# A change to a kernel

A Trainium2 kernel in Tile. Each change is traced through the code before it is run; then its result is given, and at the end why.

## The inputs

From the reference program:

~~~python
kernel_name = 'mk_seq_postln_d1_jaxref_r4_6ea376'
~~~

The reference program's inputs, by name, type and shape:

~~~text
L0_attn_x: float32 [1, 4096, 256]
L0_attn_Wqkv_w: float32 [256, 256]
L0_attn_Wqkv_b: float32 [256]
L0_attn_U: float32 [16, 32]
L0_attn_Wo_w: float32 [256, 256]
L0_ffn_w1_w: float32 [1024, 256]
L0_ffn_w1_s: float32 [1024]
L0_ffn_w2_w: float32 [1024, 256]
L0_ffn_w2_s: float32 [1024]
L0_ffn_h1_w: float32 [1024, 1024]
L0_ffn_h1_s: float32 [1024]
L0_ffn_h2_w: float32 [1024, 1024]
L0_ffn_h2_s: float32 [1024]
L0_ffn_w3_w: float32 [256, 1024]
L0_ffn_w3_s: float32 [256]
~~~

## The kernel

This version passes the check below. Parts that the changes do not touch are left out, as marked.

~~~python
from contextlib import ExitStack
import concourse.bass as bass
import concourse.tile as tile
from concourse import mybir
from concourse.bass import ts
from concourse.masks import make_identity
from concourse._compat import with_exitstack
F32 = mybir.dt.float32
F32R = mybir.dt.float32r
I32 = mybir.dt.int32
BF16 = mybir.dt.bfloat16
AF = mybir.ActivationFunctionType
ALU = mybir.AluOpType
AX = mybir.AxisListType
PSUM = bass.MemoryType.PSUM
P = 128
N = 4096
D = 256
H = 16
DK = D // H
HALF = DK // 2
NT = N // P
QB = 512
NQB = N // QB
NKT = N // P
DH = 1024
NC = DH // P
BT = 4
VROW = H * (DK + 1) + 16
ROUND = 12582912.0
LN_EPS = 1e-5
@with_exitstack
def attn_ffn_kernel(
    ctx: ExitStack,
    tc: tile.TileContext,
    x: bass.AP,
    wqkvT: bass.AP,
    bqkv: bass.AP,
    uT: bass.AP,
    woT: bass.AP,
    w1T: bass.AP,
    s1: bass.AP,
    w2T: bass.AP,
    s2: bass.AP,
    h1T: bass.AP,
    hs1: bass.AP,
    h2T: bass.AP,
    hs2: bass.AP,
    w3T: bass.AP,
    s3: bass.AP,
    s3row: bass.AP,
    bias2: bass.AP,
    csq: bass.AP,
    csk: bass.AP,
    blockmask: bass.AP,
    out: bass.AP,
):
    nc = tc.nc
    x_t = x.rearrange("(t p) d -> p t d", p=P)
    out_t = out.rearrange("(t p) d -> p t d", p=P)
    const = ctx.enter_context(tc.tile_pool(name="const", bufs=1))
    stat = ctx.enter_context(tc.tile_pool(name="stat", bufs=4))
    ident = const.tile([P, P], F32, name="ident")
    make_identity(nc, ident)
    identb = const.tile([P, P], BF16, name="identb")
    make_identity(nc, identb)
    ones = const.tile([P, P], F32, name="ones")
    nc.gpsimd.memset(ones, 1.0)
    eps = const.tile([P, 1], F32, name="eps")
    nc.gpsimd.memset(eps, LN_EPS)
    minus_half = const.tile([P, BT], F32, name="minus_half")
    nc.gpsimd.memset(minus_half, -0.5)
    most = const.tile([P, BT, 2], F32, name="most")
    nc.gpsimd.memset(most, 1e-6)
    dram = ctx.enter_context(tc.tile_pool(name="dram", bufs=1, space=bass.MemoryType.DRAM))
    y_dram = [dram.tile([QB, D], F32, name=f"y_dram{b}") for b in range(NQB)]
    q_dram = [dram.tile([H, 2, DK, QB], F32, name=f"q_dram{b}") for b in range(NQB)]
    k_dram = [dram.tile([2, 2, DK, H, N // H], F32, name=f"k_dram{b}") for b in range(NQB)]
    ma_dram = [dram.tile([32, P], F32, name=f"ma_dram{b}") for b in range(2)]
    flag = const.tile([1, 1], I32, name="flag")
    sgn_qkv = const.tile([P, 2, D], BF16, name="sgn_qkv")
    alpha_qkv = const.tile([P, D], F32, name="alpha_qkv")
    sgn_o = const.tile([P, 2, D], BF16, name="sgn_o")
    alpha_o = const.tile([P, D], F32, name="alpha_o")
    total_o = const.tile([P, 1], F32, name="total_o")
    bias_bc = const.tile([P, D], F32, name="bias_bc")
    scales = {}
    for name, src in (("s1", s1), ("s2", s2), ("hs1", hs1), ("hs2", hs2), ("s3", s3)):
        scales[name] = const.tile([P, src.shape[1]], F32, name=f"sc_{name}")
    def magnitudes(w, wabs, bank):
        nc.scalar.activation(wabs, w, AF.Abs)
        ps = bank([P, 512], F32)
        for k in range(2):
            nc.tensor.matmul(
                ps[:, :D], lhsT=ones, rhs=wabs[:, k, :], start=(k == 0), stop=(k == 1)
            )
        return ps
    def signs(w, neg, ps, sgn, alpha):
        tot = stat.tile([P, 1], F32, name="ttot")
        nc.vector.tensor_reduce(tot, ps[:, :D], AX.X, ALU.add)
        th = stat.tile([P, 1], F32, name="tth")
        nc.vector.tensor_scalar(th, tot, 1.0 / (D * D), 0.05, ALU.mult, ALU.mult)
        nth = stat.tile([P, 1], F32, name="tnth")
        nc.vector.tensor_scalar(nth, th, -1.0, None, ALU.mult)
        nc.vector.tensor_scalar(neg, w, nth, None, ALU.is_le)
        nc.vector.scalar_tensor_tensor(sgn, w, th, neg, ALU.is_ge, ALU.subtract)
        nc.vector.tensor_scalar(alpha, ps[:, :D], 1.0 / D, None, ALU.mult)
    def quantize_steps(src, bank, eng, ma7=None):
        held = {}
        def biggest(i):
            tiles = slice(0, BT) if i is None else slice(i, i + 1)
            nc.vector.tensor_reduce(
                most[:, tiles, 0], src[:, tiles], AX.X, ALU.max, apply_absolute_value=True
            )
        def limit():
            held["ma"] = stat.tile([P, BT], F32, name="ma")
            nc.vector.tensor_reduce(held["ma"], most, AX.X, ALU.max)
        def sevenths():
            held["ma7"] = stat.tile([P, BT], F32, name="ma7") if ma7 is None else ma7
            nc.scalar.activation(held["ma7"], held["ma"], AF.Copy, scale=1.0 / 7.0)
        def inverse():
            held["rec"] = stat.tile([P, BT], F32, name="rec")
            nc.vector.reciprocal(held["rec"], held["ma"])
        def integers():
            t = quantp.tile([P, BT, D], F32, name="qtmp")
            rec = held["rec"].unsqueeze(2).broadcast_to([P, BT, D])
            eng.tensor_tensor(t, src, rec, ALU.mult)
            eng.tensor_scalar(t, t, 7.0, ROUND, ALU.mult, ALU.add)
            eng.tensor_scalar(t, t, 1.0, -ROUND, ALU.mult, ALU.add)
            held["q"] = quantp.tile([P, BT, D], BF16, name="qint")
            eng.tensor_scalar(held["q"], t, 7.0, -8.0, ALU.min, ALU.max)
        def transposed():
            pt = bank([P, 2, BT, P], BF16)
            for k in range(2):
                for i in range(BT):
                    nc.tensor.transpose(pt[:, k, i, :], held["q"][:, i, ts(k, P)], identb)
            held["qT"] = quantp.tile([P, 2, BT, P], BF16, name="qT")
            nc.scalar.copy(held["qT"], pt)
        return held, biggest, (limit, sevenths, inverse), integers, transposed
    def project(held, sgn, bank, i0, evacuate):
        ps = bank([P, 512], F32)
        for i in range(i0, i0 + 2):
            for k in range(2):
                nc.tensor.matmul(
                    ps[:, ts(i - i0, D)],
                    lhsT=held["qT"][:, k, i, :],
                    rhs=sgn[:, k, :],
                    start=(k == 0),
                    stop=(k == 1),
                )
        for i in range(i0, i0 + 2):
            evacuate(i, ps[:, ts(i - i0, D)], held["ma7"][:, i : i + 1])
    kpool = ctx.enter_context(tc.tile_pool(name="kpool", bufs=2))
    kprep = ctx.enter_context(tc.tile_pool(name="kprep", bufs=1))
    wpool = ctx.enter_context(tc.tile_pool(name="wpool", bufs=1))
    xpool = ctx.enter_context(tc.tile_pool(name="xpool", bufs=1))
    quantp = ctx.enter_context(tc.tile_pool(name="quantC", bufs=1))
    w1_sb = wpool.tile([P, 2, DH], F32R, name="w1_sb")
    def load_weights(sb, src, k0):
        n = min(sb.shape[1], 2)
        for k in range(0, sb.shape[1], n):
            nc.gpsimd.dma_start(
                out=sb[:, k : k + n, :],
                in_=src[(k0 + k) * P : (k0 + k + n) * P, :].rearrange("(k p) o -> p k o", p=P),
            )
    x_bufs = [xpool.tile([P, BT, D], F32, name=f"xs{i}") for i in range(3)]
    xs = {b: x_bufs[b % 3] for b in range(NT // BT)}
    def load_x(b):
        nc.sync.dma_start(out=xs[b], in_=x_t[:, ts(b, BT), :])
    def layernorm_steps(t, between=False):
        mv = stat.tile([P, BT, 2], F32, name="mv")
        sd = stat.tile([P, BT], F32, name="sd")
        inv = []
        def measure():
            for i in range(BT):
                st = stat.tile([P, 6], F32, name="st")
                nc.vector.bn_stats(st, t[:, i, :])
                nc.vector.bn_aggr(mv[:, i, :], st)
        def root():
            if not between:
                nc.scalar.activation(sd, mv[:, :, 1], AF.Sqrt, bias=eps)
                return
            nc.gpsimd.tensor_scalar(sd, mv[:, :, 1], LN_EPS, None, ALU.add)
            r = stat.tile([P, BT], F32, name="rs")
            nc.gpsimd.tensor_tensor(r, sd, minus_half, ALU.pow)
            for _ in range(2):
                e = stat.tile([P, BT], F32, name="rse")
                nc.gpsimd.tensor_tensor(e, r, r, ALU.mult)
                nc.gpsimd.tensor_tensor(e, e, sd, ALU.mult)
                nc.gpsimd.tensor_scalar(e, e, -0.5, 1.5, ALU.mult, ALU.add)
                nc.gpsimd.tensor_tensor(r, r, e, ALU.mult)
            inv.append(r)
        def scale():
            if between:
                rs = inv.pop()
            else:
                rs = stat.tile([P, BT], F32, name="rs")
                nc.vector.reciprocal(rs, sd)
            for i in range(BT):
                nc.vector.tensor_scalar(
# ... lines 201 to 203 left out
                    rs[:, i : i + 1],
                    ALU.subtract,
                    ALU.mult,
                )
        return measure, root, scale
    def front_steps(b, bank):
        xb = xs[b]
        yb = quantp.tile([P, BT, D], F32, name="yb")
        nc.sync.dma_start(out=yb, in_=y_dram[b].rearrange("(t p) d -> p t d", p=P))
        def evacuate(i, ps, ma7):
            o = quantp.tile([P, D], F32, name="o", bufs=2)
            nc.vector.scalar_tensor_tensor(o, ps, ma7, alpha_o, ALU.mult, ALU.mult)
            nc.gpsimd.tensor_tensor(xb[:, i, :], xb[:, i, :], o, ALU.add)
        held, biggest, measure_y, quantized, transposed = quantize_steps(yb, bank, nc.vector)
        def integers():
            biggest(None)
            for f in measure_y:
                f()
            quantized()
        measure, root, scale = layernorm_steps(xb, b == 0)
        return [
            integers,
            transposed,
            lambda: project(held, sgn_o, bank, 0, evacuate),
            lambda: project(held, sgn_o, bank, 2, evacuate),
            measure,
            root,
            scale,
        ]
    def parts(dst, k, g, split, eng):
        eng(dst[:, k, 0, :], g)
        if split:
            nc.vector.tensor_tensor(dst[:, k, 1, :], g, dst[:, k, 0, :].bitcast(F32), ALU.subtract)
    def transpose_x(b, k, xT, split, bank, eng):
        ps = bank([P, 512], F32)
        for i in range(BT):
            nc.tensor.transpose(ps[:, ts(i, P)], xs[b][:, i, ts(k, P)], ident)
        parts(xT, k, ps, split, eng)
    left = []
    w3_sb = wpool.tile([P, NC, D], F32R, name="w3_sb")
    xTs = {0: w3_sb.rearrange("p (k i a) d -> p k i (a d)", k=2, i=2)}
    last_unit = x_bufs[2].rearrange("p i d -> p (i d)")
    with ExitStack() as actx:
        big = actx.enter_context(tc.tile_pool(name="big", bufs=1))
        rot = actx.enter_context(tc.tile_pool(name="rot", bufs=1))
        v_all = big.tile([P, NT, VROW], F32, name="v_all")
        v_chunk = v_all[:, :, : H * (DK + 1)].rearrange("p t (c e) -> p t c e", e=DK + 1)
        ma_parts = [big.tile([P, 32], F32, name=f"ma_parts{i}") for i in range(2)]
        ma_turned = big.tile([P, 32], F32, name="ma_turned")
        cs_k = big.tile([P, 2, N // H], F32, name="cs_k")
        alpha2 = big.tile([P, 2], F32, name="alpha2")
        bias2_sb = big.tile([P, 2], F32, name="bias2")
        gmat = big.tile([P, P], F32, name="gmat")
        minus = big.tile([P, P], F32R, name="minus")
        m_parts = big.tile([P, 2, 2, 2, BT], F32R, name="m_parts")
        m_turned = big.tile([P, 32], F32, name="m_turned")
        m_rows = [big.tile([P, QB], F32R, name=f"m_rows{i}") for i in range(2)]
        y_raw = [dram.tile([QB, 4, 32], F32, name=f"y_raw{i}") for i in range(2)]
        m_dram = [dram.tile([32, P], F32, name=f"m_dram{i}") for i in range(2)]
        qpool = actx.enter_context(tc.tile_pool(name="qpool", bufs=2))
        ppool = actx.enter_context(tc.tile_pool(name="ppool", bufs=6))
        ps_sc = actx.enter_context(tc.tile_pool(name="ps_sc", bufs=2, space=PSUM))
        ps_av = actx.enter_context(tc.tile_pool(name="ps_av", bufs=1, space=PSUM))
        ps_1 = actx.enter_context(tc.tile_pool(name="ps_1", bufs=3, space=PSUM))
        def bank1(shape, dt):
            return ps_1.tile(shape, dt, name="ps1")
        def load_tables(b):
            cs = rot.tile([P, 2, QB], F32, name="cs_q")
            nc.sync.dma_start(out=cs, in_=csq[:, :, ts(b, QB)])
            return cs
        def set_up():
            nc.sync.dma_start(out=x_bufs[0], in_=x_t[:, ts(0, BT), :])
            tw, wabs, neg = (
                ppool.tile([P, 2, D], F32, name=name, tag="pr") for name in ("tw", "tabs", "tneg")
# ... lines 278 to 280 left out
            small = ppool.tile([P, 2 * QB], F32, name="small", tag="pr")
# ... lines 282 to 297 left out
            start_scales(0, held)
            nc.sync.dma_start(out=x_bufs[1], in_=x_t[:, ts(1, BT), :])
            nc.sync.dma_start(out=bias_bc, in_=bqkv.partition_broadcast(P))
            set_constants()
# ... lines 302 to 325 left out
        def output_weights():
            held = {}
            def load():
                held["w"] = quantp.tile([P, 2, 2, D], F32, name="two", tag="yb")
                nc.sync.dma_start(
                    out=held["w"][:, 0], in_=woT.rearrange("(k p) o -> p k o", p=P)
                )
            def sums():
                ps = magnitudes(held["w"][:, 0], held["w"][:, 1], bank1)
                nc.scalar.activation(
                    alpha_o, ps[:, :D], AF.Copy, scale=1.0 / D, accum_out=total_o
                )
            def steps():
                w, a = held["w"][:, 0], held["w"][:, 1]
                th = stat.tile([P, 1], F32, name="tth")
                nc.gpsimd.tensor_scalar(th, total_o, 1.0 / D, 0.05, ALU.mult, ALU.mult)
                nth = stat.tile([P, 1], F32, name="tnth")
                nc.gpsimd.tensor_scalar(nth, th, -1.0, None, ALU.mult)
                nc.gpsimd.tensor_scalar(a, w, nth, None, ALU.is_le)
                nc.gpsimd.tensor_scalar(w, w, th, None, ALU.is_ge)
                nc.gpsimd.tensor_tensor(sgn_o, w, a, ALU.subtract)
            return load, sums, steps
        pick = kpool.tile([P, N], F32R, name="kT")
# ... lines 349 to 369 left out
        def set_constants():
            nc.gpsimd.memset(minus.bitcast(F32), -1.0)
            nc.gpsimd.memset(m_parts.bitcast(F32), 0.0)
            for i in range(2):
                nc.scalar.activation(
                    m_rows[i].rearrange("p (k q) -> p k q", q=P),
                    ident.unsqueeze(1).broadcast_to([P, BT, P]),
                    AF.Copy,
                    scale=0.0,
                )
            nc.gpsimd.memset(v_chunk[:, :, :, DK : DK + 1], 1.0)
            nc.gpsimd.memset(v_all[:, :, H * (DK + 1) :], 0.0)
        def start_scales(b, held):
            nc.vector.transpose(ma_turned, ma_parts[b % 2])
            rows = ma_dram[b % 2]
            nc.sync.dma_start(out=rows.rearrange("r (b c) -> b r c", b=4), in_=ma_turned)
            held["scale"] = rot.tile([P, QB], F32, name="scale")
            nc.sync.dma_start(
                out=held["scale"],
                in_=rows[:BT].rearrange("t p -> (t p)").unsqueeze(0).broadcast_to([P, QB]),
            )
        def even_odd(b, held, o):
            if not o:
                held["eo"] = kprep.tile([P, 2, QB], F32, name="eo", tag="kr")
            x = held["eo"][:, o]
            ps = bank1([P, QB], F32)
            for k in range(2):
                nc.tensor.matmul(
                    ps,
                    lhsT=sgn_qkv[:, k, o::2],
                    rhs=held["qT"][:, k].rearrange("p t q -> p (t q)"),
                    start=(k == 0),
                    stop=(k == 1),
                )
            if b:
                nc.scalar.activation(x, ps, AF.Copy, scale=alpha2[:, o : o + 1])
                nc.gpsimd.tensor_tensor(x, x, held["scale"], ALU.mult)
                nc.gpsimd.tensor_scalar(x, x, bias2_sb[:, o : o + 1], None, ALU.add)
            else:
                nc.vector.scalar_tensor_tensor(
# ... lines 410 to 412 left out
        def two(key):
            return [rot.tile([P, 2, QB], F32, name=f"{key}{i}") for i in range(2)]
        def queries(b, held):
            t, u = two("rot")
            eng, copies = (nc.gpsimd, nc.gpsimd.tensor_copy) if b else (nc.vector, nc.scalar.copy)
            c, s = (held["cs"][:, i].unsqueeze(1).broadcast_to([P, 2, QB]) for i in range(2))
            eng.tensor_tensor(t, held["eo"], c, ALU.mult)
            eng.tensor_tensor(u, held["eo"], s, ALU.mult)
            eng.tensor_tensor(t[:, 0], t[:, 0], u[:, 1], ALU.subtract)
            eng.tensor_tensor(u[:, 0], u[:, 0], t[:, 1], ALU.add)
            q = kprep.tile([P, 4, 2, QB], F32R, name="qk", tag="kn")
            held["parts"] = q
            for h, x in enumerate((t[:, 0], u[:, 0])):
                copies(q[:, h, 0], x)
                eng.tensor_tensor(q[:, h, 1], x, q[:, h, 0].bitcast(F32), ALU.subtract)
        def store_queries(b, held):
            for h in range(2):
                for i in range(2):
                    nc.sync.dma_start(
                        out=q_dram[b][:, i, ts(h, HALF)],
                        in_=held["parts"][:, h, i].bitcast(F32),
                    )
        def rotate_keys(b, held, eng):
            if b:
                t, u = two("rot")
            else:
                t, u = (ppool.tile([P, 2, QB], F32, name="rk", tag="pr") for i in range(2))
# ... lines 440 to 443 left out
            eng.tensor_tensor(u.rearrange(by_head, j=2), eo, s, ALU.mult)
            eng.tensor_tensor(t[:, 0], t[:, 0], u[:, 1], ALU.subtract)
            eng.tensor_tensor(u[:, 0], u[:, 0], t[:, 1], ALU.add)
            held["halves"] = t[:, 0], u[:, 0]
        def regroup_keys(held):
            held["keys"] = kprep.tile([P, 2, QB], F32, name="keys", tag="krT")
            for x in range(2):
                for h in range(2):
                    nc.sync.dma_start(
                        out=held["keys"][64 * h : 64 * h + 64, x],
                        in_=held["halves"][h][64 * x : 64 * x + 64],
                    )
        def times_g(b, held, x):
            ps = bank1([P, QB], F32)
            nc.tensor.matmul(ps, lhsT=gmat, rhs=held["keys"][:, x], start=True, stop=True)
            high, low = (held["parts"][:, 2 + x, i] for i in range(2))
            nc.scalar.copy(high, ps)
            nc.vector.tensor_tensor(low, ps, high.bitcast(F32), ALU.subtract)
        def place_queries(held, qT):
            ps = bank1([P, QB], F32)
            for n in range(4):
                h, i = divmod(n, 2)
                nc.tensor.matmul(
                    ps,
                    lhsT=pick_q[:, h, i],
                    rhs=held["parts"][:, h, i],
                    start=(n == 0),
                    stop=(n == 3),
                )
            nc.scalar.copy(qT, ps)
        def place_keys(held, kT, g):
            ps = bank1([P, QB], F32)
            for k in range(2):
                x, c = divmod(2 * g + k, 8)
                for n in range(4):
                    j, i = divmod(n, 2)
                    o = 80 - 64 * j - DK * i
                    nc.tensor.matmul(
                        ps[:, ts(k, N // H)],
                        lhsT=pick_k[:, c, o : o + P],
                        rhs=held["parts"][:, 2 + x, i, ts(j, N // H)],
                        start=(n == 0),
                        stop=(n == 3),
                    )
            nc.scalar.copy(kT[:, ts(g, QB)], ps)
        def store_keys(b, held, x):
            for i in range(2):
                for j in range(2):
                    nc.sync.dma_start(
                        out=k_dram[b][j, i, :, ts(x, 8)].rearrange("e c n -> c e n"),
                        in_=held["parts"][:, 2 + x, i, ts(j, N // H)].bitcast(F32),
                    )
        def load_keys(pair, kT, j, d):
            row = 64 * j + 32 * d
            nc.sync.dma_start(
                out=kT[row : row + 32].bitcast(F32),
                in_=k_dram[pair][j].rearrange("i e c n -> (i e) (c n)"),
            )
        def load_queries(u):
            pair, qb = divmod(u, NQB)
            qTs[u] = qpool.tile([P, QB], F32R, name="qT", bufs=3)
            for j in range(2):
                for i in range(2):
                    row = 64 * j + 2 * DK * i
                    nc.sync.dma_start(
                        out=qTs[u][row : row + 2 * DK, :].bitcast(F32),
                        in_=q_dram[qb][2 * pair + j, i].unsqueeze(0).broadcast_to([2, DK, QB]),
                    )
        def natural(b, held, i0):
            def evacuate(i, ps, ma7):
                v = v_chunk[:, b * BT + i, :, :DK]
                ps, scale, bias = (
                    x.rearrange("p (c e) -> p c e", e=DK) for x in (ps, alpha_qkv, bias_bc)
                )
                nc.scalar.activation(v, ps, AF.Copy, scale=ma7)
                def rest():
                    nc.gpsimd.tensor_tensor(v, v, scale, ALU.mult)
                    nc.gpsimd.tensor_tensor(v, v, bias, ALU.add)
                held.setdefault("rest", []).append(rest)
            project(held, sgn_qkv, bank1, i0, evacuate)
        NU = (H // 2) * NQB
        LAG = NKT + 8
        AVLAG = 4
        kTs, qTs, mxs, ms, avs, probs = {}, {}, {}, {}, {}, {}
        yas, yts, y4s, ys = {}, {}, {}, {}
        todo = {}
        def at(step, f):
            todo.setdefault(step, []).append(f)
        def largest(s):
            u, i = divmod(s, NKT)
            qt, ck = divmod(i, NKT // BT) if u else divmod(i, BT)[::-1]
            if i == 0:
                mxs[u] = stat.tile([P, BT, 2, NKT // BT], F32, name="mx")
            both = ps_sc.tile([P, 2, QB], F32, name="sc") if s < LAG else None
            ps = [
                ps_1.tile([P, 512], F32, name="ps1") if both is None else both[:, j]
                for j in range(2)
            ]
            for j in range(2):
                rows = slice(64 * j, 64 * j + 64)
                nc.tensor.matmul(
                    ps[j],
                    lhsT=qTs[u][rows, ts(qt, P)],
                    rhs=kTs[u // NQB][rows, ts(ck, 512)],
                    start=True,
                    stop=True,
                )
            if both is not None:
                nc.vector.tensor_reduce(mxs[u][:, qt, :, ck], both, AX.X, ALU.max)
            else:
# ... lines 554 to 557 left out
            if i == NKT - 1:
                m = stat.tile([P, 2, BT], F32, name="m")
                nc.vector.tensor_reduce(
                    m, mxs.pop(u).rearrange("p t j c -> p j t c"), AX.X, ALU.max
                )
                ms[u] = m
        def largest_parts(u):
            parts, m = m_parts[:, 0], ms.pop(u)
            nc.scalar.copy(parts[:, :, 0, :], m)
            nc.gpsimd.tensor_tensor(
                parts[:, :, 1, :], m, parts[:, :, 0, :].bitcast(F32), ALU.subtract
            )
        def largest_rows(u):
            nc.vector.transpose(
                m_turned, m_parts.bitcast(F32).rearrange("p a j k t -> p (a j k t)")
            )
            rows = m_dram[u % 2]
            nc.sync.dma_start(out=rows.rearrange("r (b c) -> b r c", b=4), in_=m_turned)
            rows = rows[: 4 * BT].rearrange("(j k t) c -> j k (t c)", j=2, k=2)
            for j in range(2):
                nc.sync.dma_start(
                    out=m_rows[u % 2][64 * j : 64 * j + 2, :].bitcast(F32), in_=rows[j]
                )
        def weights(s):
            u, kt = divmod(s, NKT)
            ps = ps_sc.tile([P, 2, QB], F32, name="sc")
            for first in (True, False):
                for j in range(2):
                    rows = slice(64 * j, 64 * j + 64)
                    nc.tensor.matmul(
                        ps[:, j, :],
                        lhsT=minus[rows, :] if first else kTs[u // NQB][rows, ts(kt, P)],
                        rhs=m_rows[u % 2][rows, :] if first else qTs[u][rows, :],
                        start=first,
                        stop=not first,
                    )
            pr = ppool.tile([P, 2, QB], F32, name="pr")
            nc.scalar.activation(pr, ps, AF.Exp)
            probs[s] = pr
        def values(s):
            u, kt = divmod(s, NKT)
            pair = u // NQB
            if kt == 0:
                avs[u] = ps_av.tile([P, QB], F32, name="av")
# ... lines 602 to 615 left out
        def finish(u):
            if u < NU - 1:
                yas[u] = qpool.tile([P, QB], F32, name="ya", bufs=1)
            else:
                yas[u] = last_unit[:, :QB]
            nc.scalar.copy(yas[u], avs.pop(u))
            if u < NU - 1:
                yts[u] = qpool.tile([P, QB], F32, name="yt", bufs=1)
        def turn_last():
            yas[NU - 1] = last_unit[:, :QB]
            yts[NU - 1] = quantp.tile([P, BT * D], F32, name="yt", tag="qtmp")[:, :QB]
            for i in range(8):
                turn(NU - 1, i)
            gather(NU - 1)
        def turn(u, i):
            nc.vector.transpose(yts[u][:, ts(i, 64)], yas[u][:, ts(i, 64)])
        def gather(u):
            del yas[u]
            raw = y_raw[u % 2]
            yt = yts.pop(u).rearrange("p (b e) -> p b e", e=32)
            for strip in range(4):
                nc.sync.dma_start(
# ... lines 638 to 640 left out
            if u < NU - 1:
                y4s[u] = qpool.tile([P, BT, 2, 2, 32], F32, name="y4", bufs=1)
# ... lines 643 to 650 left out
        def add_strips(u):
            y4 = y4s.pop(u)
            if u < NU - 1:
                ys[u] = qpool.tile([P, BT, 2, DK + 1], F32, name="y", bufs=1)
            else:
                ys[u] = y4[:, :, :, 0, : DK + 1]
            nc.gpsimd.tensor_tensor(
                ys[u], y4[:, :, :, 0, : DK + 1], y4[:, :, :, 1, : DK + 1], ALU.add
            )
        def divide(u):
            pair, qb = divmod(u, NQB)
            y = ys.pop(u)
            den = stat.tile([P, BT, 2], F32, name="den")
            nc.vector.reciprocal(den, y[:, :, :, DK])
            yu = stat.tile([P, BT, 2, DK], F32, name="yu", bufs=2)
# ... lines 666 to 677 left out
        differ = big.tile([P, 64], F32, name="differ")
        nc.gpsimd.memset(differ, 0.0)
        chunks = [
            w[ts(k, P), :] for w, n in ((w1T, 2), (w2T, 2), (h1T, NC), (h2T, NC)) for k in range(n)
        ] + [w3T[ts(k, 4 * P), :].rearrange("(k p) o -> p k o", p=P) for k in range(NC // 4)]
        def check_weights(i):
            w = wchunks[i] = x_bufs[i % 2].rearrange("p i d -> p (i d)")
            nc.sync.dma_start(
                out=w if i < 20 else w.rearrange("p (k o) -> p k o", o=D), in_=chunks[i]
            )
            r = quantp.tile([P, DH], F32R, name="wround", tag="qtmp")
            nc.gpsimd.tensor_copy(r, w)
            nc.gpsimd.tensor_tensor(w, w, r.bitcast(F32), ALU.subtract)
        def difference(i, half):
            w = wchunks[i][:, ts(half, DH // 2)]
            nc.scalar.activation(w, w, AF.Abs, accum_out=differ[:, 2 * i + half : 2 * i + half + 1])
        def set_flag():
            d = stat.tile([P, 1], F32, name="differs")
            nc.vector.tensor_reduce(d, differ, AX.X, ALU.max)
            ps = ps_1.tile([P, 512], F32, name="ps1")
            nc.tensor.transpose(ps[:1, :P], d, ident)
            top = stat.tile([1, 1], F32, name="top")
            nc.vector.tensor_reduce(top, ps[:1, :P], AX.X, ALU.max)
            nc.vector.tensor_scalar(flag, top, 0.0, None, ALU.is_gt)
        with tc.manual_schedule():
# ... lines 703 to 714 left out
            kTs[0] = kpool.tile([P, N], F32R, name="kT")
            qTs[0] = qpool.tile([P, QB], F32R, name="qT", bufs=3)
# ... lines 717 to 738 left out
            for b in range(1, NQB):
                first = NKT * (b - 1)
                if b > 1:
# ... lines 742 to 744 left out
                    at(
                        first - 24,
                        lambda b=b: nc.sync.dma_start(out=x_bufs[b % 2], in_=x_t[:, ts(b, BT), :]),
                    )
                    for i in range(BT):
# ... lines 750 to 755 left out
                def tables(b=b, h=h):
                    start_scales(b, h)
                    h["cs"] = load_tables(b)
                t = {
                    1: (0, 3, 5, 6, 7, 21, 36, 13, 16, 29),
                    2: (9, 11, 13, 15, 16, 24, 21, 17, 20, 30),
                }.get(b, (-2, 6, 8, 10, 11, 22, 16, 12, 15, 28))
                at(first + t[0], tables)
                at(first + t[1], transposed)
# ... lines 765 to 776 left out
            def load_scales():
                for name, src in (("s1", s1), ("s2", s2), ("hs1", hs1), ("hs2", hs2), ("s3", s3)):
                    nc.sync.dma_start(out=scales[name], in_=src)
            at(NKT * NQB, load_scales)
            for u in range(NU):
                pair, qb = divmod(u, NQB)
                if qb == 2 and pair + 1 < H // 2:
                    def start_keys(pair=pair, u=u):
                        kTs[pair + 1] = kpool.tile([P, N], F32R, name="kT")
                        for i in range(4):
                            at(
                                NKT * u + 40 + 8 * i,
                                lambda i=i: load_keys(pair + 1, kTs[pair + 1], i // 2, i % 2),
                            )
# ... lines 791 to 811 left out
            def load_w2(k):
                w2_sb[k] = kprep.tile([P, 1, DH], F32R, name=f"w2_{k}", tag=("kr", "krT")[k])
                load_weights(w2_sb[k], w2T, k)
            for k in range(2):
                at(last - 230 + 10 * k, lambda k=k: load_w2(k))
            def load_h1(i):
                if i:
                    h1_sb[1] = kprep.tile([P, NC // 2, DH], F32R, name="h1b", tag="kn")
                else:
                    h1_sb[0] = kpool.tile([P, NC // 2, DH], F32R, name="h1a", tag="kT")
                load_weights(h1_sb[i], h1T, i * NC // 2)
            for i in range(2):
                at(last - 180 + 40 * i, lambda i=i: load_h1(i))
                at(last - 90, lambda i=i: load_x(i))
            def start_front():
                steps = front_steps(0, lambda shape, dt: ps_1.tile(shape, dt, name="ps1"))
                for i, f in zip((0, 6, 10, 12, 16, 18, 20), steps):
                    at(last + 2 + i, f)
                def first_xT(k):
                    transpose_x(0, k, xTs[0], True, bank1, nc.vector.tensor_copy)
                for k in range(2):
                    at(last + 28 + 2 * k, lambda k=k: first_xT(k))
            at(last - 60, start_front)
            for s in range(NKT * NU + LAG + AVLAG + 4):
                while todo.get(s):
                    todo[s].pop(0)()
                if s < NKT * NU and s % 2:
                    largest(s)
                if 0 <= s - LAG < NKT * NU:
                    weights(s - LAG)
                if s < NKT * NU and not s % 2:
                    largest(s)
    with ExitStack() as fctx:
        wpool2 = fctx.enter_context(tc.tile_pool(name="wpool2", bufs=1))
        s3_bc = wpool2.tile([P, D], F32, name="s3_bc")
        nc.sync.dma_start(out=s3_bc, in_=s3row.partition_broadcast(P))
        hpool = fctx.enter_context(tc.tile_pool(name="hpool", bufs=2))
        tmp = fctx.enter_context(tc.tile_pool(name="tmp", bufs=2))
        psum = fctx.enter_context(tc.tile_pool(name="psC", bufs=8, space=PSUM))
        h2_sb[0] = kpool.tile([P, NC // 2, DH], F32R, name="h2a", tag="kT")
        h2_sb[1] = wpool2.tile([P, NC // 2, DH], F32R, name="h2b")
        for i in range(2):
            load_weights(h2_sb[i], h2T, i * NC // 2)
        def bank(shape, dt):
            return psum.tile(shape, dt, name="ps_mm")
        def ffn(split):
            np_ = 2 if split else 1
            dt = F32R if split else F32
            nb = NT // BT
            def product(w, o, src):
                ps = bank([P, 512], F32)
                sbs, dram_w = w
                n = dram_w.shape[0] // P
                if not split:
                    wo = tmp.tile([P, NC, P], F32, name="wo", bufs=1)[:, :n, :]
                    nc.sync.dma_start(
                        out=wo, in_=dram_w[:, ts(o, P)].rearrange("(k p) o -> p k o", p=P)
                    )
                for k in range(n):
                    sb, ks = sbs[k * len(sbs) // n], k % (n // len(sbs))
                    for i in range(np_):
                        nc.tensor.matmul(
                            ps,
                            lhsT=sb[:, ks, ts(o, P)] if split else wo[:, k, :],
                            rhs=src[:, k, i, :],
                            start=(k == 0 and i == 0),
                            stop=(k == n - 1 and i == np_ - 1),
                        )
                return ps
            fTs = {}
            def next_xT(b):
                xTs[b] = tmp.tile([P, 2, np_, BT * P], dt, name="xT", bufs=1)
                for k in range(2):
                    transpose_x(b, k, xTs[b], split, bank, nc.scalar.copy)
            def gates(b, o, ha):
                pa = product(((w1_sb,), w1T), o, xTs[b])
                pb = product((w2_sb, w2T), o, xTs[b])
                gate = tmp.tile([P, BT * P], F32, name="gate", bufs=3)
                nc.scalar.activation(gate, pa, AF.Silu, scale=scales["s1"][:, o : o + 1])
                g = gate if split else ha[:, o, 0, :]
                nc.vector.scalar_tensor_tensor(
                    g, pb, scales["s2"][:, o : o + 1], gate, ALU.mult, ALU.mult
                )
                return g
            def hidden(w, sc, o, ha, hb):
                ps = product(w, o, ha)
                g = tmp.tile([P, BT * P], F32, name="gate", bufs=3) if split else hb[:, o, 0, :]
                nc.scalar.activation(g, ps, AF.Gelu, scale=scales[sc][:, o : o + 1])
                if split:
                    parts(hb, o, g, split, nc.vector.tensor_copy)
            def last_layer(b, o, ha):
                ps = product(((w3_sb,), w3T), o, ha)
                fTs[o] = tmp.tile([P, BT * P], F32, name="fT", tag="gate", bufs=3)
                nc.scalar.activation(fTs[o], ps, AF.Copy, scale=scales["s3"][:, o : o + 1])
            def add_up(b, o):
                pt = bank([P, 512], F32)
                for i in range(BT):
                    nc.tensor.transpose(pt[:, ts(i, P)], fTs[o][:, ts(i, P)], ident)
                nc.vector.tensor_tensor(
                    xs[b][:, :, ts(o, P)],
                    xs[b][:, :, ts(o, P)],
                    pt.rearrange("p (i d) -> p i d", d=P),
                    ALU.add,
                )
            def last_tokens(b, i, hb):
                ps = bank([P, 512], F32)[:, :D]
                for k in range(NC):
                    for part in range(2):
                        nc.tensor.matmul(
                            ps,
                            lhsT=hb[:, k, part, ts(i, P)],
                            rhs=w3_sb[:, k, :],
                            start=(k == 0 and part == 0),
                            stop=(k == NC - 1 and part == 1),
                        )
                f = tmp.tile([P, BT * P], F32, name="f", tag="gate", bufs=3)[:, :D]
                nc.vector.tensor_tensor(f, ps, s3_bc, ALU.mult)
                nc.vector.tensor_tensor(xs[b][:, i, :], xs[b][:, i, :], f, ALU.add)
            def end_steps(b, i):
                t = xs[b][:, i, :]
                mv = stat.tile([P, 2], F32, name="mv1")
                sd = stat.tile([P, 1], F32, name="sd1")
                st = stat.tile([P, 6], F32, name="st")
                nc.vector.bn_stats(st, t)
                nc.vector.bn_aggr(mv, st)
                nc.scalar.activation(sd, mv[:, 1:2], AF.Sqrt, bias=eps)
                def rest():
                    rs = stat.tile([P, 1], F32, name="rs1")
                    nc.vector.reciprocal(rs, sd)
                    nc.vector.tensor_scalar(t, t, mv[:, 0:1], rs, ALU.subtract, ALU.mult)
                    nc.sync.dma_start(out=out_t[:, b * BT + i, :], in_=t)
                return rest
            def store(b):
                nc.sync.dma_start(out=out_t[:, ts(b, BT), :], in_=xs[b])
            def hlayer():
                return hpool.tile([P, NC, np_, BT * P], dt, name="h")
            if not split:
                next_xT(0)
            for b in range(nb):
                fronts = ends = None
                ha = hlayer()
                g = None
                for o in range(NC + 1):
                    held, g = g, gates(b, o, ha) if o < NC else None
                    if o and split:
                        parts(ha, o - 1, held, split, nc.scalar.copy)
                    if not b and o == 1:
                        left[0]()
                    if b and o < 2:
                        add_up(b - 1, o)
                    if o == 4 and b + 1 < nb:
                        fronts = front_steps(b + 1, bank)
                if not b and split:
                    load_weights(w3_sb, w3T, 0)
                if b:
                    ends = layernorm_steps(xs[b - 1])
                hb = hlayer()
                for o in range(NC):
                    hidden((h1_sb, h1T), "hs1", o, ha, hb)
                    if o == 0 and ends:
                        ends[0]()
                    if not b and o in (2, 3):
                        left[o - 1]()
                    if fronts:
                        step = {1: 0, 4: 1, 5: 2, 6: 3, 7: 4}.get(o)
                        if step is not None:
                            fronts[step]()
                ha, hb = hb, hlayer()
                for o in range(NC):
                    hidden((h2_sb, h2T), "hs2", o, ha, hb)
                    if o == 0:
                        if fronts:
                            fronts[5]()
                        if ends:
                            ends[1]()
                        if fronts:
                            fronts[6]()
                        if ends:
                            ends[2]()
                            store(b - 1)
                    if o == 1 and b + 2 < nb:
                        load_x(b + 2)
                    if o == 3 and b + 1 < nb:
                        next_xT(b + 1)
                if split and b == nb - 1:
                    rest = None
                    for i in range(BT):
                        last_tokens(b, i, hb)
                        before, rest = rest, end_steps(b, i)
                        if before:
                            before()
                    rest()
                else:
                    for o in range(2):
                        last_layer(b, o, hb)
            if not split:
                for o in range(2):
                    add_up(nb - 1, o)
                for f in layernorm_steps(xs[nb - 1]):
                    f()
                store(nb - 1)
        differs = nc.values_load(flag[0:1, 0:1], min_val=0, max_val=1)
        with tc.If(differs == 0) as cmp:
            with tc.manual_schedule():
                ffn(True)
        with cmp.Else():
            with tc.manual_schedule():
                ffn(False)
def kernel(**inputs):
    import numpy as np
    import concourse.bacc as bacc
    from concourse.bass_utils import run_bass_kernel_spmd
    a = {k.removeprefix("L0_"): np.asarray(v) for k, v in inputs.items()}
    inv = (1.0 / np.float32(10000.0) ** (np.arange(HALF, dtype=np.float32) / np.float32(HALF)))
    ang = np.arange(N, dtype=np.float32)[:, None] * inv.astype(np.float32)
    ang = ang.astype(np.float64)
    tables = [f(ang).astype(np.float32) for f in (np.cos, np.sin)]
    same = (np.arange(P) // HALF % 8)[:, None] == np.arange(P) // DK
    def per_partition(s):
        return s.reshape(NC, P).T
    arrays = {
        "x": a["attn_x"].reshape(N, D),
        "wqkvT": a["attn_Wqkv_w"].T,
        "bqkv": a["attn_Wqkv_b"].reshape(1, D),
        "uT": a["attn_U"].T,
        "woT": a["attn_Wo_w"].T,
        "w1T": a["ffn_w1_w"].T,
        "s1": per_partition(a["ffn_w1_s"]),
        "w2T": a["ffn_w2_w"].T,
        "s2": per_partition(a["ffn_w2_s"]),
        "h1T": a["ffn_h1_w"].T,
        "hs1": per_partition(a["ffn_h1_s"]),
        "h2T": a["ffn_h2_w"].T,
        "hs2": per_partition(a["ffn_h2_s"]),
        "w3T": a["ffn_w3_w"].T,
        "s3": a["ffn_w3_s"].reshape(2, P).T,
        "s3row": a["ffn_w3_s"].reshape(1, D),
        "bias2": a["attn_Wqkv_b"].reshape(P, 2),
        "csq": np.stack([np.tile(t.T, (H, 1)) for t in tables], 1),
        "csk": np.stack(
            [t.reshape(N // H, H, HALF).transpose(1, 2, 0).reshape(P, N // H) for t in tables], 1
        ),
        "blockmask": np.where(same, np.float32(DK**-0.5), np.float32(0.0)),
    }
    nc = bacc.Bacc("TRN2", target_bir_lowering=False, num_devices=1)
    in_map, args = {}, []
    for name, v in arrays.items():
        v = np.ascontiguousarray(v)
        in_map[f"in_{name}"] = v
        args.append(
            nc.dram_tensor(f"in_{name}", v.shape, mybir.dt.from_np(v.dtype), kind="ExternalInput").ap()
        )
    o = nc.dram_tensor("out_0", (N, D), F32, kind="ExternalOutput").ap()
    with tile.TileContext(nc) as tc:
        attn_ffn_kernel(tc, *args, o)
    r = run_bass_kernel_spmd(nc, [in_map], core_ids=[0])
    return r.results[0]["out_0"].reshape(1, N, D)
~~~

## The check

Each version is built for the chip and then run in the instruction-level simulator with its race detector on. The run must end, and the outputs must be finite and agree with the reference within bounds. A version can fail by a data race, a semaphore race, a deadlock, NaN or inf, wrong values, a read of memory that it has not written, or a refusal by the build. The simulator fills memory that was never written with NaN and refuses most reads of bytes that still belong to an earlier tile. Tile gives a tile its slot at its first write; tiles of one tag take their slots in the order in which the code first writes them, while other ready work may be reordered; a deadlock over slots is found when the kernel is built. The race detector takes semaphore waits and drains, with what follows from them, as order. Queue order serves between TensorE's matmuls and transposes, except in the row-tile case below; on another engine it does not order a compute instruction's write after an earlier compute instruction's read, whatever the distance. It also counts as data races, when nothing orders them, two engines on one PSUM bank and 32-partition quadrant, reads included; two matmuls from different row tiles of one tiling mode into one bank and quadrant; and two Pool instructions in which different Q7 cores both read or both write the same 16 partitions, the cores being counted from each operand's start partition. A wait on an engine's compute instruction covers its earlier compute instructions. Most reads of SBUF or PSUM bytes last written under another tensor's name are refused, padding included.

## Change 1, to the kernel above

~~~diff
--- before.py
+++ after.py
@@ -77,6 +77,8 @@
     q_dram = [dram.tile([H, 2, DK, QB], F32, name=f"q_dram{b}") for b in range(NQB)]
     k_dram = [dram.tile([2, 2, DK, H, N // H], F32, name=f"k_dram{b}") for b in range(NQB)]
     ma_dram = [dram.tile([32, P], F32, name=f"ma_dram{b}") for b in range(2)]
+    x_dram = [dram.tile([BT * D, P], F32, name=f"x_dram{b}") for b in range(2)]
+    f_dram = [dram.tile([QB, D], F32, name=f"f_dram{b}") for b in range(2)]
     flag = const.tile([1, 1], I32, name="flag")
     sgn_qkv = const.tile([P, 2, D], BF16, name="sgn_qkv")
     alpha_qkv = const.tile([P, D], F32, name="alpha_qkv")
@@ -883,6 +885,48 @@
                 xTs[b] = tmp.tile([P, 2, np_, BT * P], dt, name="xT", bufs=1)
                 for k in range(2):
                     transpose_x(b, k, xTs[b], split, bank, nc.scalar.copy)
+            turned = {}
+            def x_blocks(b):
+                t = quantp.tile([P, BT * D], F32, name="x32", tag="qtmp")
+                x = xs[b].rearrange("p t d -> p (t d)")
+                for i in range(2):
+                    nc.vector.transpose(t[:, ts(i, 512)], x[:, ts(i, 512)])
+                for q in range(4):
+                    nc.sync.dma_start(
+                        out=x_dram[b % 2][:, ts(q, 32)].rearrange("(j r) c -> r j c", r=32),
+                        in_=t[32 * q : 32 * q + 32].rearrange("r (j c) -> r j c", c=32),
+                    )
+                turned[b] = quantp.tile([P, BT, 2, P], F32, name="xt", tag="yb")
+                nc.sync.dma_start(
+                    out=turned[b].rearrange("p t k n -> p (t k) n"),
+                    in_=x_dram[b % 2].rearrange("(j p) n -> p j n", p=P),
+                )
+            def x_parts(b):
+                x = turned.pop(b)
+                xTs[b] = tmp.tile([P, 2, np_, BT * P], dt, name="xT", bufs=1)
+                for k in range(2):
+                    high, low = (
+                        xTs[b][:, k, i].rearrange("p (t n) -> p t n", n=P) for i in range(2)
+                    )
+                    nc.scalar.copy(high, x[:, :, k])
+                    nc.vector.tensor_tensor(low, x[:, :, k], high.bitcast(F32), ALU.subtract)
+            def f_blocks(b, o):
+                t = quantp.tile([P, QB], F32, name="f32", tag=("qint", "qT")[o])
+                nc.vector.transpose(t, fTs[o])
+                for q in range(4):
+                    nc.sync.dma_start(
+                        out=f_dram[b % 2][:, o * P + 32 * q : o * P + 32 * q + 32].rearrange(
+                            "(j c) r -> c j r", c=32
+                        ),
+                        in_=t[32 * q : 32 * q + 32].rearrange("c (j r) -> c j r", r=32),
+                    )
+                if o:
+                    turned["f"] = quantp.tile([P, BT, D], F32, name="fn", tag="qtmp")
+                    nc.sync.dma_start(
+                        out=turned["f"], in_=f_dram[b % 2].rearrange("(t p) d -> p t d", p=P)
+                    )
+            def f_add(b):
+                nc.vector.tensor_tensor(xs[b], xs[b], turned.pop("f"), ALU.add)
             def gates(b, o, ha):
                 pa = product(((w1_sb,), w1T), o, xTs[b])
                 pb = product((w2_sb, w2T), o, xTs[b])
@@ -957,8 +1001,10 @@
                         parts(ha, o - 1, held, split, nc.scalar.copy)
                     if not b and o == 1:
                         left[0]()
-                    if b and o < 2:
+                    if b and o < 2 and not split:
                         add_up(b - 1, o)
+                    if b and o < 2 and split:
+                        f_blocks(b - 1, o)
                     if o == 4 and b + 1 < nb:
                         fronts = front_steps(b + 1, bank)
                 if not b and split:
@@ -969,17 +1015,21 @@
                 for o in range(NC):
                     hidden((h1_sb, h1T), "hs1", o, ha, hb)
                     if o == 0 and ends:
+                        if split:
+                            f_add(b - 1)
                         ends[0]()
                     if not b and o in (2, 3):
                         left[o - 1]()
                     if fronts:
-                        step = {1: 0, 4: 1, 5: 2, 6: 3, 7: 4}.get(o)
+                        step = {2: 0, 5: 1, 6: 2, 7: 3}.get(o)
                         if step is not None:
                             fronts[step]()
                 ha, hb = hb, hlayer()
                 for o in range(NC):
                     hidden((h2_sb, h2T), "hs2", o, ha, hb)
-                    if o == 0:
+                    if o == 0 and fronts:
+                        fronts[4]()
+                    if o == 1:
                         if fronts:
                             fronts[5]()
                         if ends:
@@ -989,10 +1039,15 @@
                         if ends:
                             ends[2]()
                             store(b - 1)
-                    if o == 1 and b + 2 < nb:
-                        load_x(b + 2)
-                    if o == 3 and b + 1 < nb:
+                    if o == 2:
+                        if split and b + 1 < nb:
+                            x_blocks(b + 1)
+                        if b + 2 < nb:
+                            load_x(b + 2)
+                    if o == 3 and b + 1 < nb and not split:
                         next_xT(b + 1)
+                if split and b + 1 < nb:
+                    x_parts(b + 1)
                 if split and b == nb - 1:
                     rest = None
                     for i in range(BT):
@@ -1011,7 +1066,7 @@
                     f()
                 store(nb - 1)
         differs = nc.values_load(flag[0:1, 0:1], min_val=0, max_val=1)
-        with tc.If(differs == 0) as cmp:
+        with tc.If(differs == 1) as cmp:
             with tc.manual_schedule():
                 ffn(True)
         with cmp.Else():
~~~

### Trace

**Step 1. The hunks in order.**
- Hunk 1 adds four DRAM tiles: `x_dram` 2 × [1024, 128] and `f_dram` 2 × [512, 256]. No SBUF.
- Hunk 2 adds `x_blocks` (tags "qtmp", "yb"), `x_parts` (`xT`), `f_blocks` (tags "qint", "qT", "qtmp") and `f_add`.
- Hunk 3 keeps `add_up(b - 1, o)` for `not split` and puts `f_blocks` in its place for split.
- Hunk 4 puts `f_add` before `ends[0]`, moves fronts 0..3 to o = 2, 5, 6, 7 of h1, and fronts[4] to h2 o = 0.
- The same hunk moves fronts[5], [6] and ends[1], [2] to h2 o = 1.
- Hunk 5 puts `x_blocks` and `load_x(b + 2)` at h2 o = 2, and `x_parts` after the h2 loop for split.
- Hunk 6 turns `tc.If(differs == 0)` into `differs == 1`.

**Step 2. Which branch runs?** `set_flag` gives 1 if any weight differs from its F32R rounding, else 0. With flag 0, the Else now runs: `ffn(False)`, plain F32 with weights streamed from DRAM. With flag 1, `ffn(True)` would run with rounded weights. The printed lines do not give the weights. The per-channel scales `ffn_w1_s` and the two-branch design suggest small integers, exact in F32R, hence flag 0. Both branches compute the same function when the flag is 0, so the flip alone does not change the result. Flag 1 stays as a residual risk.

**Step 3. Values in the Else branch.** `next_xT(0)` first fills `xTs[0]` [P, 2, 1, 512] from `xs[0]`, replacing the python entry for `w3_sb`. The high-only `parts` call has split False, so only index 0 is written, and `np_` = 1 reads only index 0. `product` loads `wo[:, :n, :]` by DMA: n = 2 for w1 and w2, 8 for the others; the matmul reads the same n slices. `start` is k == 0 and `stop` is k == n-1. In `gates` g is `ha[:, o, 0, :]`, in `hidden` `hb[:, o, 0, :]`. All eight o are written before the next layer reads them. Nothing unwritten is read.

**Step 4. Does the True branch, traced first, leave python state that breaks the Else?** `fTs` and `turned` are local to `ffn`. `xTs` entries are rewritten before use: entry 0 by `next_xT(0)`, b+1 at h2 o = 3. `turn_last` resets `yas[NU - 1]` and `yts[NU - 1]`, so `left` can be called again. Parts of `gather` and `divide` are left out; their calls keep the same order among themselves.

**Step 5. New front placement, Else, b = 0.** At gates o = 4 `front_steps(1, bank)` loads yb. At h1 o = 2 `left[1]` goes before fronts[0]; formerly fronts[0] came at o = 1. Can that meet a live tag? `turn_last` at gates o = 1 writes "yt" under tag "qtmp", read by `gather` in the same call. The integers take "qtmp" afterwards, as before. Transposed at 5, projects at 6 and 7, measure at h2 o = 0, root and scale at h2 o = 1, `next_xT(1)` at o = 3. Every consumer follows its producer in code order, and Tile sets the semaphores.

**Step 6. Middle trip, Else, b = 3.** `add_up(2, 0)` and `add_up(2, 1)` at gates o = 0, 1 add into `xs[2]`; ends[0] measures at h1 o = 0; ends[1], ends[2] and `store(2)` come at h2 o = 1. `load_x(5)` at h2 o = 2 writes `x_bufs[5 % 3]` = buffer 2, which is `xs[2]`, after the store. Tile tracks that write after the DMA read. "mv" has 4 slots, with two live (front and end). For b = 7 fronts is None, and `o == 0 and fronts` skips it; the end steps still run.

**Step 7. b = 0 and `last_unit`.** `load_x(2)` overwrites `x_bufs[2]`, which holds the last unit until `left[2]` at h1 o = 3. The load is now later, at h2 o = 2, which only widens the distance.

**Step 8. "gate" slots (3), True.** fT0 and fT1 of b-1, then gate 0 fill three. `f_blocks(b-1, 0)` reads fT0 at o = 0; gates(1) takes that slot afterwards. `f_blocks(b-1, 1)` reads fT1 at o = 1, ahead of gates(2). No cycle over slots, the same reading points as `add_up` had.

**Step 9. quantp tags, True.** Each of the four below has one slot.
- "qint": f32 at gates o = 0, then the integers at h1 o = 2.
- "qT": f32 at gates o = 1, then transposed at h1 o = 5.
- "qtmp": fn at gates o = 1, read by `f_add` at h1 o = 0; qtmp at h1 o = 2; x32 at h2 o = 2.
- "yb": yb at gates o = 4, read at h1 o = 2; xt at h2 o = 2, read in `x_parts`; next yb at the next gates o = 4.

Sizes: f32 is 512 × 4 = 2048 B, qint 4 × 256 × 2 = 2048 B, qT 2048 B; x32, xt, fn are 4096 B, equal to qtmp and yb. No growth, no overlap.

**Step 10. Shapes of the new DMAs.** `x_dram[:, ts(q, 32)]` as "(j r) c -> r j c" is [32, 32, 32]; `t[32q:32q+32]` gives [32, 32, 32]. The 32 × 32 block transpose (the Trainium skill says VectorE transposes 32×32 blocks only) gives t[32q+r, 32j+c] = x[32q+c, 32j+r], so `x_dram` holds column by token. Reading it as [128, 8, 128] matches (t k) = 8. `f_dram[:, 32 columns]` as "c j r" is [32, 16, 32], matching t's 512 = 16 × 32, with token 32j+c and feature 32q+r. SBUF partitions stay in dim 0 and no DMA touches PSUM.

**Step 11. Operands.** VectorE transposes F32 SBUF to SBUF; `x_parts` copies to F32R on ScalarE and subtracts on VectorE with both inputs from partition 0. All legal. `x_parts` reads `x[:, :, k]` as [P, 4, 128], matching the "p (t n)" views.

**Step 12. DRAM order.** The four writes to `x_dram[b % 2]` and the read of the whole go on one queue. The Trainium skill says a queue does not order two DMAs and that the completion semaphore does. These are DRAM pool tiles, so Tile records the dependency and waits. The same holds for `f_dram`.

**Step 13. PSUM in the Else.** `psC` has 8 slots of one bank each; `product`, `add_up`, `transposed` and `project` all take whole banks. Start and stop groups do not interleave inside one tile. Nothing shares a bank between live tiles.

**Step 14. Weighing.** No fault was met. The riskiest new access is in the branch now executed: `load_x(b + 2)` over `xs[b - 1]`, closed by `store(b - 1)` at h2 o = 1 ahead of it. For the build of the other branch it is the one-slot "qtmp" chain, closed by `f_add(b - 1)` at h1 o = 0 before fronts[0] at o = 2. What remains open is the fallback path's run in the simulator and the flag's value. The forecast is a pass.

Verdict before the run: it passes the check (chance of passing: 85 in 100).

### Result

The version passed the check.

## Why change 1 passed

A near version deadlocked:

~~~text
DeadlockException: Deadlock detected!
Tile gate_35267 (needed by I-35268, InstActivation from kernel.py::934) is waiting for a slot of tag 'gate' (without tag= or offset=, a tile's tag is its name) of pool 'tmp' (bufs=3); all of that tag's slots are held by fT_35222, fT_35241, gate_35254.
Tile ps_mm_35335 (needed by I-35336, InstMatmult from kernel.py::875) is waiting for a slot of tag 'ps_mm' (without tag= or offset=, a tile's tag is its name) of pool 'psC' (bufs=8); all of that tag's slots are held by ps_mm_35257, ps_mm_35262, ps_mm_35278, ps_mm_35283, ps_mm_35301, ps_mm_35306, ps_mm_35316, ps_mm_35321.
[cut]
~~~

From that version to this one:

~~~diff
--- before.py
+++ after.py
@@ -1004,6 +1004,6 @@
                     if b and o < 2 and not split:
                         add_up(b - 1, o)
-                    if b and o in (1, 2) and split:
-                        f_blocks(b - 1, o - 1)
+                    if b and o < 2 and split:
+                        f_blocks(b - 1, o)
                     if o == 4 and b + 1 < nb:
                         fronts = front_steps(b + 1, bank)
~~~

The tightest place is the tag "gate" of pool `tmp`, with `bufs=3`, in the split branch. `last_layer` of block b-1 leaves `fTs[0]` and `fTs[1]` under that tag, and the `gate` tile of `gates(b, 0)` takes the third slot. That tile lives until `parts(ha, 0, ...)`, which is issued after `gates(b, 1)`. So the tile of `gates(b, 1)` needs one fT finished first. `if b and o < 2 and split: f_blocks(b - 1, o)` does that: `nc.vector.transpose(t, fTs[o])` for fT 0 is issued at o = 0, ahead of `gates(b, 1)`.

The near version calls `f_blocks(b - 1, o - 1)` at o = 1 and 2. `gate_35267` then waits while `fT_35222`, `fT_35241` and `gate_35254` hold the three slots. Under `tc.manual_schedule()` every release sits behind it: on VectorE the transpose and the `parts` subtract follow the product that reads the new gate, and on ScalarE the `parts` copy follows I-35268. The eight held `ps_mm` tiles are likely the backlog of TensorE running ahead, not a second cause.

The message supplies the slot rule and holders; the code supplies the order. The build traces both branches, so this is met whichever one runs.

On a chip. No chip run of this version is shown, and a pass in the simulator leaves that open.

The trace in hindsight. The forecast was right. Step 8 decided it: three slots filled by fT 0, fT 1 and gate 0, with fT 0 read at o = 0 before `gates(b, 1)`. The near run confirms that count exactly, holder for holder. Step 14 ranked `load_x(b + 2)` and the "qtmp" chain as the riskiest places, while the near failure lay in "gate". Step 2 guessed that the flag is 0; no message shows which branch was simulated, so the pass settles only the branch that ran, plus the slot order of both at build. Steps 4 and 5 leaned on the left-out parts of `gather` and `divide` and on unseen contents of `left`.

To carry over. When the reader that releases a carried-over tile is moved under a manual schedule, count the live tiles of its tag at each trip and check that the release is issued before the first write needing its slot, in a branch that may never run too.
